# A change to a kernel

A Trainium2 kernel in raw Bass. Each change is traced through the code before it is run; then its result is given, and at the end why.

## The inputs

From the reference program:

~~~python
kernel_name = 'mk_metaformer_d2_conv_nhwc128_3f5a04'
~~~

The reference program's inputs, by name, type and shape:

~~~text
x: float32 [32, 56, 56, 128]
L0_conv_rpb_table: float32 [169, 4]
L0_conv_w_qkv: float32 [384, 128]
L0_conv_w_proj: float32 [128, 128]
L0_conv_b_proj: float32 [128]
L0_ffn_router_w: float32 [128, 8]
L0_ffn_router_b: float32 [8]
L0_ffn_expert_w: float32 [8, 128, 128]
L0_ffn_expert_b: float32 [8, 128]
L1_conv_Wf: float32 [128, 260]
L1_conv_bf: float32 [260]
L1_conv_k0: float32 [3, 3, 1, 128]
L1_conv_k1: float32 [5, 5, 1, 128]
L1_conv_k2: float32 [7, 7, 1, 128]
L1_conv_Wh: float32 [128, 128]
L1_conv_bh: float32 [128]
L1_conv_gamma: float32 [128]
L1_conv_beta: float32 [128]
L1_conv_Wp: float32 [128, 128]
L1_conv_bp: float32 [128]
L1_ffn_W: float32 [128, 128]
L1_ffn_V: float32 [128, 128]
L1_ffn_gamma: float32 [128]
L1_ffn_beta: float32 [128]
~~~

## The kernel

This version passes the check below. Parts that the changes do not touch are left out, as marked.

~~~python
from contextlib import ExitStack
import concourse.bass as bass
from concourse import mybir
F32 = mybir.dt.float32
ALU = mybir.AluOpType
ACT = mybir.ActivationFunctionType
AX = mybir.AxisListType
P = 128
C = 128
IMG = 56
PIX = IMG * IMG
WS = 7
SHIFT = 3
WTOK = WS * WS
HEADS = 4
# ... lines 16 to 18 left out
BANK = 512
MANY = 1 << 20
class Step:
    def __init__(self, loop, unroll, off):
        self.loop, self.unroll, self.off = loop, unroll, off
        self.is_static = isinstance(loop, int)
    def __add__(self, k):
        return Step(self.loop, self.unroll, self.off + k)
    def __sub__(self, k):
        return self + -k
    def val(self, scale=1, plus=0):
        return self.loop * (self.unroll * scale) + (self.off * scale + plus)
    def slot(self, n):
        assert self.unroll % n == 0
        return self.off % n
    def turn(self, n, scale=1, plus=0):
        return self.loop * (self.unroll // n * scale) + (self.off // n * scale + plus)
# ... lines 36 to 48 left out
def hold(eng, sem, value, ticks):
    eng.wait_ge(sem, value)
    eng.sem_inc(ticks, 1)
class Stage:
    def __init__(self, nc, name):
        self.nc, self.name, self.ctx, self.used = nc, name, ExitStack(), []
    def sb(self, name, shape):
        return self.ctx.enter_context(self.nc.sbuf_tensor(f"{self.name}_{name}", shape, F32))
    def ps(self, name, shape):
        return self.ctx.enter_context(self.nc.psum_tensor(f"{self.name}_{name}", shape, F32))
    def sem(self, name):
        self.used.append(self.ctx.enter_context(self.nc.semaphore(f"{self.name}_{name}")))
        return self.used[-1]
    def sems(self, name, n):
        return [self.sem(f"{name}{i}") for i in range(n)]
    def clear(self):
        with self.nc.Block() as block:
            @block.gpsimd
            def _(pool):
# ... lines 68 to 72 left out
def dram(ap, offset, dims):
    return bass.AP(ap.tensor, offset, [list(d) for d in dims])
def row_to_all(ap, n, offset=0):
    return dram(ap, offset, [(0, P), (1, n)])
def attention_stage(nc, B, x_win, w_qkv_t, w_proj_t, b_proj, rpb_rev, shift_mask, ident, x1):
    N = B * 8
    PAIRS, W = 4, 8
    SCALE = float(HD) ** -0.5
    EPS = 1e-6
    U = 8
    S = Stage(nc, "att")
    with S.ctx:
# ... lines 85 to 97 left out
        xnT = S.sb("xnT", [C, W * WTOK])
# ... lines 99 to 114 left out
        ticks = S.sem("ticks")
# ... lines 116 to 147 left out
        def _(sp):
# ... lines 149 to 151 left out
            SIDE = 2 * WS - 1
            for h in range(HEADS):
                for r1 in range(WS):
                    off = h * SIDE * SIDE + (WS - 1 - r1) * SIDE + WS - 1
                    sp.dma_start(dram(rel_dram, (h * WTOK + r1 * WS) * WTOK, [(WS, WS), (WTOK, WS), (1, WS)]),
                                 dram(rpb_rev, off, [(SIDE, WS), (-1, WS), (1, WS)])).then_inc(rel_spread, 16)
            sp.wait_ge(rel_spread, 16 * HEADS * WS)
            sp.wait_ge(rel_zero, 1)
            for base in (0, 64):
                sp.dma_start(relb[base:base + WTOK, :, :],
                             dram(rel_dram, 0, [(WTOK, WTOK), (WTOK * WTOK, HEADS), (1, WTOK)])).then_inc(rel_in, 16)
# ... lines 163 to 168 left out
            def step(n, first, last):
# ... lines 170 to 177 left out
                for odd in range(2):
                    for part in range(2):
                        at = part * IMG * 28 * C + n.off % 8 * WTOK * 4 * C + odd * C
# ... lines 181 to 189 left out
        def _(pool):
# ... lines 191 to 197 left out
            def norm(n):
# ... lines 199 to 204 left out
                pool.sem_inc(ticks, 1)
# ... lines 206 to 212 left out
            def step(n, first, last):
# ... lines 214 to 216 left out
                if last < -2:
                    if first >= 2:
                        pool.wait_ge(xT_out, n.val(1, -1))
                        pool.sem_inc(ticks, 1)
# ... lines 221 to 223 left out
        def _(act):
# ... lines 225 to 230 left out
            def qk(n):
                act.wait_ge(f1_full, n.val(2, 1))
                act.activation(qT[:], pf[:, 1, 0:W * WTOK], ACT.Copy, scale=SCALE).then_inc(q_out, 1)
# ... lines 234 to 238 left out
            def probs_by_key(n):
                for half in range(2):
                    act.wait_ge(turned[half], n.val(1, 1))
                    copy(prT[:, half, :, :].rearrange("t q i -> t (q i)"), pb[:, half, :]).then_inc(prT_out[half], 1)
# ... lines 243 to 270 left out
        def _(dve):
# ... lines 272 to 283 left out
            def layer_stats(n):
                a, s = n.slot(4), n.slot(8)
                dve.wait_ge(x_in[s], n.turn(8, 32, 32))
# ... lines 287 to 320 left out
            def step(n, first, last):
# ... lines 322 to 326 left out
                if last < -3:
                    if first >= 1:
                        dve.wait_ge(normed, n.val())
                        dve.sem_inc(ticks, 1)
# ... lines 331 to 338 left out
        def _(pe):
# ... lines 340 to 342 left out
            def turn(n, first):
                pe.wait_ge(normed, n.val(1, 1))
                if first >= 1:
                    pe.wait_ge(k_out, n.val())
                for t in range(PAIRS):
                    ins = pe.transpose(pf[:, 0, t * P:(t + 1) * P], xn[:, n.slot(4), t, :], idn[:])
                ins.then_inc(f0_full, 1)
            def qk(n, first):
# ... lines 351 to 353 left out
                pe.matmul(pf[:, 1, 0:W * WTOK], wqkv[:, 0:C], xnT[:], start=True, stop=True).then_inc(f1_full, 1)
                pe.matmul(pf[:, 0, 0:W * WTOK], wqkv[:, C:2 * C], xnT[:], start=True, stop=True).then_inc(f0_full, 1)
# ... lines 356 to 375 left out
            def turn_probs(n, first):
# ... lines 377 to 379 left out
                for half in range(2):
                    if half == 1 and first >= 1:
                        hold(pe, x1_ready, n.val(), ticks)
                    for pair in range(PAIRS):
                        at = pair * HEADS + 2 * half
                        ins = pe.transpose(pb[:, half, pair * P:(pair + 1) * P],
                                           pr[:, at:at + 2, :].rearrange("p h j -> p (h j)"), idn[:])
                    ins.then_inc(turned[half], 1)
            def attend(n):
# ... lines 389 to 391 left out
                for w in range(W):
                    pair, i0 = w // 2, (w % 2) * 64
# ... lines 394 to 429 left out
def expert_stage(nc, B, x1, router_w, router_b, expert_w, expert_b, erank, ident, x2, kernels, gvec_dram, group_dram, rows_dram):
# ... lines 431 to 434 left out
    E = EXPERTS
# ... lines 436 to 439 left out
    U = 4
    S = Stage(nc, "moe")
    with S.ctx:
# ... lines 443 to 455 left out
        xnT = S.sb("xnT", [C, 2, T, P])
# ... lines 457 to 459 left out
        one = S.sb("one", [P, 2, T, E])
        best = S.sb("best", [P, 2, T])
        top = S.sb("top", [P, 2, T])
        gap = S.sb("gap", [P, T])
        share = S.sb("share", [P, 2, T])
        part = S.sb("part", [P, 2, T, E])
# ... lines 466 to 475 left out
        ticks = S.sem("ticks")
# ... lines 477 to 498 left out
        def _(sp):
            for dst, src in ((idn[:], ident), (wr[:], router_w), (wr_last[:], row_to_all(router_w, E, (C - 1) * E)),
                             (we[:], dram(expert_w, 0, [(C, C), (C * C, E), (1, C)])),
                             (we_last[:], dram(expert_w, (C - 1) * C, [(0, C), (C * C, E), (1, C)])), (rank[:], erank)):
                sp.dma_start(dst, src).then_inc(const_in, 16)
            sp.wait_ge(centred, 2)
            sp.dma_start(wr[C - 1:C, :], dram(router_b, 0, [(E, 1), (1, E)])).then_inc(const_in, 16)
            sp.dma_start(we[C - 1:C, :, :], dram(expert_b, 0, [(E * C, 1), (C, E), (1, C)])).then_inc(const_in, 16)
# ... lines 507 to 509 left out
            def taps(first, last):
# ... lines 511 to 516 left out
                if first == 3:
                    sp.wait_ge(gvec_out, 16)
                    sp.dma_start(dram(group_dram, 0, [(G_ALL, 2 * QUAD), (1, G_ALL)]),
                                 dram(gvec_dram, 0, [(G_ALL, 2 * QUAD), (1, G_ALL)])).then_inc(group_in, 16)
# ... lines 521 to 540 left out
        def _(pool):
# ... lines 542 to 545 left out
            def scale(n, first):
# ... lines 547 to 587 left out
        def _(act):
            def front(n, first):
                if first >= 1:
                    act.wait_ge(expert_done[0], n.val(T, -T))
                    act.sem_inc(ticks, 1)
                for b, (t0, t1) in enumerate(HALVES):
                    act.wait_ge(turned[b], n.val(1, 1))
                    act.activation(xnT[:, n.slot(2), t0:t1, :], px[:, b, 0:(t1 - t0) * P], ACT.Copy).then_inc(xT_out[b], 1)
# ... lines 596 to 602 left out
            def shares(n):
                act.wait_ge(routing, n.val(ROUTE_OPS, GAP_READY))
                act.activation(share[:, 0, :], gap[:], ACT.Sigmoid, scale=-1.0)
                act.activation(share[:, 1, :], gap[:], ACT.Sigmoid).then_inc(shares_ready, 1)
            def pick(n, t, first):
                b = (n.off * T + t) % 2
                if first >= 1 or t >= 2:
                    act.wait_ge(paired_ready, n.val(T, t - 1))
                    act.sem_inc(ticks, 1)
# ... lines 612 to 636 left out
        def _(dve):
# ... lines 638 to 658 left out
            def wide(x):
# ... lines 660 to 767 left out
        def _(pe):
            pe.wait_ge(const_in, CONSTS + BIASES)
            def turn(n, first):
                hold(pe, normed_act, n.val(1, 1), ticks)
                pe.wait_ge(normed, n.val(TP, TP))
                for b, (t0, t1) in enumerate(HALVES):
                    if first >= 1:
                        pe.wait_ge(xT_out[b], n.val())
                    for t in range(t0, t1):
                        ins = pe.transpose(px[:, b, (t - t0) * P:(t - t0 + 1) * P], xn[:, n.slot(2), t, :], idn[:])
                    ins.then_inc(turned[b], 1)
# ... lines 779 to 785 left out
            def experts(n, t, first):
                b = (n.off * T + t) % 2
                for half in (1, 0):
# ... lines 789 to 793 left out
                    pe.matmul(pe_out[:, b, half, :], xnT[:, n.slot(2), t, :],
                              we[:, half * 4:half * 4 + 4, :].rearrange("d e c -> d (e c)"), start=True, stop=True)\
                        .then_inc(expert_done[half], 1)
            def step(n, first, last):
                if first == 0:
                    turn(n, 0)
                    logits(n, 0)
                for t in range(T):
                    experts(n, t, first)
                    if last < -1:
                        if t == 0:
                            turn(n + 1, 1)
                        if t == 1:
                            logits(n + 1, 1)
            run_steps(pe, N, U, step, 4)
# ... lines 809 to 815 stand in the diff
G_LEN = tuple(P - 1 + P * b for b in BLOCKS)
G_OFF = (0, G_LEN[0], G_LEN[0] + G_LEN[1])
G_ALL = sum(G_LEN)
TILES = 28
GRP = 4
PART = 2 * IMG
def load_quads(eng, dst, src, n, sem):
    for half in range(2):
        for row, real, rows in ((0, SHIFT, 48), (48, SHIFT + 48, 5), (IMG - SHIFT, 0, SHIFT)):
            p0 = half * IMG + real
            eng.dma_start(dst[p0:p0 + rows, :, :].rearrange("p k c -> p (k c)"),
                          dram(src, n.val(PIX * C, (half * IMG + row) * TILES * C), [(TILES * C, rows), (1, TILES * C)]))\
               .then_inc(sem, 16)
def quad_columns(g):
    at = g + SHIFT
# ... lines 831 to 833 left out
def focal_input_stage(nc, B, x2, Wf, bf, ident, q, c0, gates):
    EPS = 1e-6
    OUT = 2 * C + 4
    NG = TILES // GRP
    N = B * NG
    U = 2 * NG
# ... lines 840 to 842 left out
    S = Stage(nc, "foc")
    with S.ctx:
        idn = S.sb("idn", [P, P])
        wf = S.sb("wf", [C, OUT])
        wlast = S.sb("wlast", [C, OUT])
# ... lines 848 to 850 left out
        mv = S.sb("mv", [PART, 7, GRP, 2])
        rstd = S.sb("rstd", [PART, 7, GRP])
        nmean = S.sb("nmean", [PART, 7, GRP])
# ... lines 854 to 861 stand in the diff
        ticks = S.sem("ticks")
        const_in, centred, filled = S.sem("const_in"), S.sem("centred"), S.sem("filled")
        x_in = S.sems("x_in", 2)
# ... lines 865 to 868 left out
        c_made, c_read, g_read = S.sem("c_made"), S.sem("c_read"), S.sem("g_read")
        q_out, c_out, g_out = S.sems("q_out", 2), S.sems("c_out", 2), S.sems("g_out", 2)
        block = S.block()
# ... lines 872 to 879 stand in the diff
                sp.dma_start(dst, src).then_inc(const_in, 16)
            sp.wait_ge(centred, 1)
            sp.dma_start(wf[C - 1:C, :], dram(bf, 0, [(OUT, 1), (1, OUT)])).then_inc(const_in, 16)
# ... lines 883 to 886 left out
            def step(n, first, last):
                m, c = image(n)
                s = m.slot(2)
                if first == 0:
                    for k in range(2):
                        load_quads(sp, xin[:, k, :, :], x2, m + k, x_in[k])
                    load_freed(m + 2, n.val(1, NG))
                if c == NG - 3 and last < -2 * NG - 3:
                    load_freed(m + 3, n.val(1, NG + 3))
                if c < NG - 1:
# ... lines 897 to 914 stand in the diff
            pool.memset(halfneg[:], -0.5).then_inc(filled, 1)
            pool.memset(xn[:], 1.0).then_inc(filled, 1)
            pool.memset(xnT[:], 0.0).then_inc(filled, 1)
            pool.wait_ge(filled, 3)
            def scale(n):
# ... lines 920 to 946 left out
        def _(act):
            act.wait_ge(filled, 3)
            def norm(n, first):
# ... lines 950 to 954 left out
                for t in range(HERE, GRP):
                    ins = act.activation(xn[:, n.slot(2), t, 0:C - 1], xin[:, m.slot(2), GRP * c + t, 0:C - 1], ACT.Identity,
                                         bias=nmean[:, a, t:t + 1], scale=rstd[:, a, t:t + 1])
                ins.then_inc(normed_act, 1)
            def query(n, first):
                m, c = image(n)
                if c == 0 and first >= 2 * NG:
                    hold(act, q_out[m.slot(2)], m.turn(2, 16), ticks)
                hold(act, q_made, n.val(1, 1), ticks)
                at = c * ROWS8 * IMG
                act.activation(qs[:, m.slot(2), at:at + ROWS8 * IMG], pq[:, n.slot(2), 0:ROWS8 * IMG], ACT.Copy).then_inc(q_read, 1)
            def context(n, first):
                m, c = image(n)
# ... lines 968 to 980 stand in the diff
                        norm(n + k, k)
                query(n, first)
                if last < -9:
                    norm(n + 9, first + 9)
                context(n, first)
            run_steps(act, N, U, step, AHEAD)
        @block.vector
        def _(dve):
            dve.wait_ge(const_in, CONSTS)
            dve.tensor_tensor(wf[:], wf[:], wlast[:], ALU.subtract).then_inc(centred, 1)
# ... lines 991 to 1012 left out
                dve.scalar_tensor_tensor(out=nmean[:, a, :], in0=mv[:, a, :, 0], scalar=-1.0, in1=rstd[:, a, :],
                                         op0=ALU.mult, op1=ALU.mult).then_inc(nmean_done, 1)
            def spread(n, first):
# ... lines 1016 to 1022 stand in the diff
                for h0, hn, k0, kn, at in quad_columns(c):
                    at += h0 * EVEN + k0 * WS
                    last_col = at + (hn - 1) * EVEN + (kn - 1) * WS
                    to = xnT[:, s, 1:1 + IMG, at:last_col + 1:WS] if last_col > at else xnT[:, s, 1:1 + IMG, at:at + 1]
                    ins = dve.tensor_copy(to.rearrange("p r (h k) -> p h k r", h=hn), rows[:, h0:h0 + hn, k0:k0 + kn, :])
# ... lines 1028 to 1048 left out
        def _(pe):
            pe.wait_ge(const_in, CONSTS + BIASES)
            def turn(n, first):
                hold(pe, normed, n.val(1, 1), ticks)
                hold(pe, normed_act, n.val(1, 1), ticks)
                if first >= 2:
                    hold(pe, xT_out, n.val(1, -1), ticks)
                for t in range(GRP):
                    ins = pe.transpose(px[:, n.slot(2), t * PART:(t + 1) * PART], xn[:, n.slot(2), t, :], idn[0:PART, 0:PART])
                ins.then_inc(turned, 1)
            def query(n, first):
                m, c = image(n)
                if c == 0:
                    hold(pe, xT_out, m.val(NG, NG), ticks)
                if first >= 2:
                    hold(pe, q_read, n.val(1, -1), ticks)
                pe.matmul(pq[:, n.slot(2), 0:ROWS8 * IMG].rearrange("p (r w) -> p r w", w=IMG), wf[:, 0:C],
# ... lines 1066 to 1080 stand in the diff
                        turn(n + k, k)
                query(n, first)
                context(n, first)
                if last < -8:
                    turn(n + 8, first + 8)
            run_steps(pe, N, U, step, AHEAD)
T_ALL = P * sum(BLOCKS)
T_OFF = (0, P * BLOCKS[0], P * (BLOCKS[0] + BLOCKS[1]))
def load_taps(eng, gvec, kernels, sem):
    for k, size in enumerate(TAPS):
        r = size // 2
        at = G_OFF[k] + P - 1 + FURTHEST[k] - r * ROW - r
        for row in range(size):
            eng.dma_start(gvec[:, at + row * ROW:at + row * ROW + size],
                          dram(kernels[k], row * size, [(size * size, C), (1, size)])).then_inc(sem, 16)
def expand_taps(eng, group_dram, rows_dram, s, sem):
    for k, blocks in enumerate(BLOCKS):
        eng.dma_start(dram(rows_dram, s * QUAD * P * T_ALL + T_OFF[k], [(P * T_ALL, QUAD), (T_ALL, P), (1, P * blocks)]),
                      dram(group_dram, s * QUAD * G_ALL + G_OFF[k] + P - 1,
                           [(G_ALL, QUAD), (-1, P), (1, P * blocks)])).then_inc(sem, 16)
def convolution_stage(nc, B, c0, gates, gap_mask, ctx_all, gvec_dram, group_dram, rows_dram):
    N = C
    HALF = B // 2
    U = 8
    PER = QUAD
    AHEAD = 4
    S = Stage(nc, "conv")
    with S.ctx:
        ones = S.sb("ones", [P, P])
# ... lines 1110 to 1116 stand in the diff
        g1 = S.sb("g1", [P, B, EVEN])
        g2 = S.sb("g2", [P, B, EVEN])
        g3 = S.sb("g3", [P, B, EVEN])
        pooled = S.sb("pooled", [P, B])
        glob = S.sb("glob", [P, B])
        out = S.sb("out", [P, 2, B, PER, EVEN])
        pc = [S.ps(f"pc{k}", [P, 2, BANK]) for k in range(3)]
        pm = S.ps("pm", [P, BANK])
        ticks = S.sem("ticks")
        zeroed = S.sem("zeroed")
        const_in = S.sem("const_in")
        rows_made = S.sems("rows_made", 2)
        group_in, toep_in, c0_in = S.sems("group_in", 2), S.sems("toep_in", 2), S.sems("c0_in", 2)
        convolved = S.sems("convolved", 3)
        activated = S.sems("activated", 3)
        gated1, gated2, gated3 = S.sem("gated1"), S.sem("gated2"), S.sem("gated3")
        pooled_part, averaged, glob_ready = S.sem("pooled_part"), S.sem("averaged"), S.sem("glob_ready")
        summed, gglob, summed_glob = S.sem("summed"), S.sem("gglob"), S.sem("summed_glob")
        combined = S.sem("combined")
# ... lines 1136 to 1141 stand in the diff
            sp.dma_start(gap[:], gap_mask).then_inc(const_in, 16)
            def make_rows(g):
                s = g.slot(2)
                sp.dma_start(dram(group_dram, s * PER * G_ALL, [(G_ALL, PER), (1, G_ALL)]),
                             dram(gvec_dram, g.val(PER * G_ALL), [(G_ALL, PER), (1, G_ALL)])).then_inc(group_in[s], 16)
                hold(sp, group_in[s], g.turn(2, 16), ticks)
                expand_taps(sp, group_dram, rows_dram, s, rows_made[s])
# ... lines 1149 to 1155 stand in the diff
                sp.dma_start(toep[:, s, :, :], dram(rows_dram, s * PER * P * T_ALL, [(T_ALL, P), (P * T_ALL, PER), (1, T_ALL)]))\
                  .then_inc(toep_in[s], 16)
            def step(n, first, last):
                if n.off % PER != PER - 1:
                    return
                g = Step(n.loop, U // PER, n.off // PER)
                if first < PER:
                    load(g, 0)
                    load(g + 1, 1)
                if last + 1 < -2 * PER + 1:
                    hold(sp, toep_in[g.slot(2)], g.turn(2, 16, 16), ticks)
# ... lines 1167 to 1173 left out
            for s in range(2):
                sp.wait_ge(stored[s], 16 * (NG // 2))
        @block.gpsimd
        def _(pool):
            pool.memset(ones[:], 1.0).then_inc(zeroed, 1)
            pool.wait_ge(const_in, 32)
            def step(n, first, last):
                pool.wait_ge(activated[1], n.val(1, 1))
                if first >= 1:
                    pool.sem_inc(ticks, 1)
                    pool.wait_ge(combined, n.val())
                pool.tensor_tensor(g2[:], c2[:, n.slot(2), :, :], gate[:, 1, :, :], ALU.mult).then_inc(gated2, 1)
            run_steps(pool, N, U, step, AHEAD)
        @block.scalar
# ... lines 1188 to 1218 stand in the diff
                    act.sem_inc(ticks, 1)
                    act.wait_ge(gglob, n.val())
# ... lines 1221 to 1237 stand in the diff
            dve.wait_ge(const_in, 32)
            def products(n, first):
                s = n.slot(2)
                dve.wait_ge(activated[2], n.val(1, 1))
                dve.tensor_reduce(pooled[:], c3[:, s, :, :], AX.X, ALU.add).then_inc(pooled_part, 1)
                if first >= 1:
                    dve.wait_ge(combined, n.val())
                dve.tensor_tensor(g3[:], c3[:, s, :, :], gate[:, 2, :, :], ALU.mult).then_inc(gated3, 1)
                dve.wait_ge(gated3, n.val(1, 1))
                dve.sem_inc(ticks, 1)
                dve.wait_ge(gated1, n.val(1, 1))
                dve.tensor_tensor(g3[:], g3[:], g1[:], ALU.add).then_inc(summed, 1)
            def first_gate(n, first):
                dve.wait_ge(activated[0], n.val(1, 1))
                if first >= 1:
                    dve.sem_inc(ticks, 1)
                    dve.wait_ge(summed_glob, n.val())
                dve.tensor_tensor(g1[:], c1[:, n.slot(4), :, :], gate[:, 0, :, :], ALU.mult).then_inc(gated1, 1)
            def combine(n, first):
# ... lines 1257 to 1259 left out
                dve.sem_inc(ticks, 1)
# ... lines 1261 to 1266 left out
                if first >= 2 * PER and n.off % PER == 0:
                    dve.sem_inc(ticks, 1)
                    dve.wait_ge(stored[s], g.turn(2, 16))
                dve.sem_inc(ticks, 1)
                dve.wait_ge(gated2, n.val(1, 1))
                dve.tensor_tensor(out[:, s, :, n.off % PER, :], g3[:], g2[:], ALU.add).then_inc(combined, 1)
# ... lines 1273 to 1276 left out
                    first_gate(n, first)
                    products(n, first)
            run_steps(dve, N + 1, U, step, AHEAD)
# ... lines 1280 to 1308 stand in the diff
                    pe.wait_ge(glob_ready, n.val())
                    pe.sem_inc(ticks, 1)
# ... lines 1311 to 1328 stand in the diff
    EPS, EPS_T = 1e-3, 1e-5
    NG = TILES // GRP
    ROWS8 = IMG // NG
    COLS8 = ROWS8 * IMG
    N = B * NG
    U = 2 * NG
    AHEAD = 14
    PIECES = 17
    S = Stage(nc, "mod")
    with S.ctx:
# ... lines 1339 to 1351 left out
        cin = S.sb("cin", [TOK, 2, C, EVEN])
# ... lines 1353 to 1370 left out
        ticks = S.sem("ticks")
# ... lines 1372 to 1386 left out
        def _(sp):
            for dst, src in ((idn[:], ident), (wh[:], Wh), (wp[:], Wp), (bpr[:], row_to_all(bp, C)),
                             (gcol[:], dram(gamma, 0, [(1, C), (1, 1)])), (bcol[:], dram(beta, 0, [(1, C), (1, 1)])),
                             (hcol[:], dram(bh, 0, [(1, C), (1, 1)]))):
                sp.dma_start(dst, src).then_inc(const_in, 16)
            def load_cq(m):
# ... lines 1393 to 1399 left out
                sp.dma_start(qT[:, s, :], dram(q, m.val(PIX), [(B * PIX, C), (1, PIX)])).then_inc(q_in[s], 16)
            def store(n):
                m, c = image(n)
                s = m.slot(2)
                for h0, hn, k0, kn, at in quad_columns(c):
                    for h in range(h0, h0 + hn):
                        col = at + h * EVEN + k0 * WS
                        sp.dma_start(dram(x3, m.val(PIX * C, col * C), [(IMG * C, IMG), (WS * C, kn), (1, C)]),
                                     xin[h * IMG:(h + 1) * IMG, s, GRP * c + k0:GRP * c + k0 + kn, :]).then_inc(x3_out[s], 16)
# ... lines 1409 to 1431 left out
        def _(pool):
# ... lines 1433 to 1440 left out
            def add_bias(n):
                m, c = image(n)
                if c == 0:
                    pool.wait_ge(x_in[m.slot(2)], m.turn(2, 16 * 6, 16 * 6))
# ... lines 1445 to 1464 left out
        def _(act):
            act.wait_ge(const_in, CONSTS)
            act.wait_ge(filled, 6)
            def context_out(n, first):
# ... lines 1469 to 1471 left out
                act.activation(cT[:, n.slot(2), :], pt[:, 0:COLS8], ACT.Copy).then_inc(cT_out, 1)
            def square(n):
                m, c = image(n)
                rows = slice(c * ROWS8, (c + 1) * ROWS8)
                hold(act, gated, n.val(1, 1), ticks)
                act.activation(sq[:, m.slot(2), :, :, rows], yT[:, m.slot(2), :, :, rows], ACT.Square).then_inc(squared, 1)
# ... lines 1478 to 1504 left out
            act.activation(gout[:], pg[:, 0:C + 1], ACT.Copy).then_inc(gram_copied, 1)
        @block.vector
        def _(dve):
# ... lines 1508 to 1514 left out
            def gate(n, first):
# ... lines 1516 to 1523 left out
                rows = slice(c * ROWS8, (c + 1) * ROWS8)
# ... lines 1525 to 1603 left out
        def _(pe):
# ... lines 1605 to 1665 left out
def recurrent_stage(nc, B, x3, gram, W, w_t, v_t, gamma, beta, ident, out):
# ... lines 1667 to 1669 left out
    SUB = 4
    TT = TC // SUB
    ROWS = TT * B
    EPS, EPS_T = 1e-5, 1e-5
    COUNT = float(B * PIX)
    U = 4
    S = Stage(nc, "rec")
    with S.ctx:
# ... lines 1678 to 1708 left out
        ticks = S.sem("ticks")
# ... lines 1710 to 1720 left out
        def column(t):
            at = (t % SUB) * ROWS + (t // SUB) * B
            return slice(at, at + B)
        @block.sync
        def _(sp):
            for dst, src in ((idn[:], ident), (wnat[:], W), (wt[:], w_t), (vt[:], v_t), (gr[:], gram),
                             (gcol[:], dram(gamma, 0, [(1, C), (1, 1)])), (bcol[:], dram(beta, 0, [(1, C), (1, 1)]))):
                sp.dma_start(dst, src).then_inc(const_in, 16)
            def move(tensor, n, tile, part, sem):
# ... lines 1730 to 1750 left out
        def _(pool):
# ... lines 1752 to 1781 left out
        def _(act):
            def step(n, first, last):
                a = n.slot(2)
                for t in range(TC):
                    cs = column(t)
                    if t == 0 and first >= 2:
                        act.wait_ge(y_turned, n.val(1, -1))
                        act.sem_inc(ticks, 1)
                    act.wait_ge(added, n.val(TC, t + 1))
                    act.activation(yT[:, a, cs], ph[:, a, cs], ACT.Sigmoid).then_inc(moved, 1)
            run_steps(act, N, U, step)
        @block.vector
        def _(dve):
# ... lines 1795 to 1819 left out
            def layer_stats(n):
                a, s = n.slot(2), n.slot(4)
                dve.wait_ge(x_in[s], n.turn(4, 16 * TT, 16 * TT))
# ... lines 1823 to 1831 left out
            def finish(n, first):
                if first >= 2:
                    dve.wait_ge(stored[n.slot(2)], n.turn(2, 16 * TT))
                    dve.sem_inc(ticks, 1)
# ... lines 1836 to 1856 left out
        def _(pe):
# ... lines 1858 to 1874 left out
            def drive(n, piece):
                if piece == 0:
                    pe.wait_ge(xT_out, n.val(1, 1))
                cs = slice(piece * ROWS, (piece + 1) * ROWS)
# ... lines 1879 to 1890 left out
            def add(n, cs, before):
                for r in range(0, C, 32):
                    ins = pe.matmul(ph[r:r + 32, n.slot(2), cs], vt[:, r:r + 32], before, start=False, stop=True,
                                    skip_group_check=True)
                ins.then_inc(added, 1)
            def step(n, first, last):
# ... lines 1897 to 1902 left out
                for t in range(TC):
                    cs = column(t)
# ... lines 1905 to 1925 left out
            run_steps(pe, N, U // 2, step)
def metaformer_program(nc, B, a):
    def scratch(name, *shape):
        return nc.dram_tensor(name, shape, F32).ap()
    x1 = scratch("x1", B * PIX, C)
# ... lines 1931 to 1937 stand in the diff
    taps = scratch("gvec_dram", C, G_ALL), scratch("group_dram", 2, QUAD, G_ALL), scratch("rows_dram", 2, QUAD, P, T_ALL)
    attention_stage(nc, B, a["x_windows"], a["w_qkv_t"], a["w_proj_t"], a["b_proj"], a["rpb_rev"],
                    a["shift_mask"], a["ident"], x1)
    expert_stage(nc, B, x1, a["router_w"], a["router_b"], a["expert_w"], a["expert_b"], a["erank"], a["ident"], x2,
                 [a["k0"], a["k1"], a["k2"]], *taps)
    focal_input_stage(nc, B, x2, a["Wf"], a["bf"], a["ident"], q, c0, gates)
    convolution_stage(nc, B, c0, gates, a["gap_mask"], ctx_all, *taps)
# ... lines 1945 to 1948 left out
def _shape_constants(np):
    tok = np.arange(WTOK)
    row, col = tok // WS, tok % WS
    shift = np.zeros((P, 2, 4, WTOK), np.float32)
    for last_band in range(2):
        for w in range(8):
            part = (row >= WS - SHIFT) * last_band * 2 + (col >= WS - SHIFT) * (w == 7)
# ... lines 1956 to 1973 left out
    B = x.shape[0]
# ... lines 1975 to 2010 left out
~~~

## The check

Each version is built for the chip and then run in the instruction-level simulator with its race detector on. The run must end, and the outputs must be finite and agree with the reference within bounds. A version can fail by a data race, a semaphore race, a deadlock, NaN or inf, wrong values, a read of memory that it has not written, or a refusal by the build. The simulator fills memory that was never written with NaN and refuses most reads of bytes that still belong to an earlier tile. The race detector takes semaphore waits and drains, with what follows from them, as order. Queue order serves between TensorE's matmuls and transposes, except in the row-tile case below; on another engine it does not order a compute instruction's write after an earlier compute instruction's read, whatever the distance. It also counts as data races, when nothing orders them, two engines on one PSUM bank and 32-partition quadrant, reads included; two matmuls from different row tiles of one tiling mode into one bank and quadrant; and two Pool instructions in which different Q7 cores both read or both write the same 16 partitions, the cores being counted from each operand's start partition. A wait on an engine's compute instruction covers its earlier compute instructions. Most reads of SBUF or PSUM bytes last written under another tensor's name are refused, padding included.

## Change 1, to the kernel above

~~~diff
--- before.py
+++ after.py
@@ -809,7 +809,6 @@
 ROW = 64
 QUAD = 4
 GROUPS = C // QUAD
-ODD = IMG // 2 + 1
 EVEN = IMG // 2
 BLOCKS = (2, 3, 4)
 FURTHEST = (64, 128, 192)
@@ -854,8 +853,8 @@
         xn = S.sb("xn", [PART, 2, GRP, C])
         xnT = S.sb("xnT", [C, 2, IMG + 2, ROW])
         qs = S.sb("qs", [C, 2, PIX])
-        cs = S.sb("cs", [P, 2, C, ODD])
-        gs = S.sb("gs", [P, 2, 4, ODD])
+        cs = S.sb("cs", [P, 2, C, EVEN])
+        gs = S.sb("gs", [P, 2, 4, EVEN])
         px = S.ps("px", [P, 2, BANK])
         pq = S.ps("pq", [P, 2, BANK])
         py = S.ps("py", [P, 2, GRP, BANK // 2])
@@ -872,8 +871,6 @@
         CONSTS, BIASES = 16 * 3, 16
         def image(n):
             return Step(n.loop, 2, n.off // NG), n.off % NG
-        def pair_groups(c):
-            return [(c, GRP * c, GRP)] + ([(NG, GRP * NG, 1)] if c == NG - 1 else [])
         @block.sync
         def _(sp):
             for dst, src in ((idn[:], ident), (wf[:], Wf), (wlast[:], row_to_all(Wf, OUT, (C - 1) * OUT))):
@@ -897,18 +894,17 @@
                     return
                 hold(sp, q_read, n.val(1, 1), ticks)
                 sp.dma_start(dram(q, m.val(PIX), [(B * PIX, C), (1, PIX)]), qs[:, s, :]).then_inc(q_out[s], 16)
-                hold(sp, c_read, m.val(NG + 1, NG + 1), ticks)
-                sp.dma_start(dram(c0, m.val(C * ODD), [(B * C * ODD, P), (1, C * ODD)]),
+                hold(sp, c_read, n.val(1, 1), ticks)
+                sp.dma_start(dram(c0, m.val(C * EVEN), [(B * C * EVEN, P), (1, C * EVEN)]),
                              cs[:, s, :, :].rearrange("p c j -> p (c j)")).then_inc(c_out[s], 16)
-                hold(sp, g_read, m.val(NG + 1, NG + 1), ticks)
-                for half, j0 in ((0, 0), (1, 1)):
-                    sp.dma_start(dram(gates, m.val(EVEN, half * ROW * 4 * B * EVEN), [(4 * B * EVEN, ROW), (B * EVEN, 4), (1, EVEN)]),
-                                 gs[(1 - half) * ROW:(2 - half) * ROW, s, :, j0:j0 + EVEN]).then_inc(g_out[s], 16)
+                hold(sp, g_read, n.val(1, 1), ticks)
+                sp.dma_start(dram(gates, m.val(EVEN), [(4 * B * EVEN, P), (B * EVEN, 4), (1, EVEN)]),
+                             gs[:, s, :, :]).then_inc(g_out[s], 16)
             run_steps(sp, N, U, step, 4 * NG)
             for s in range(2):
                 images = (B + 1 - s) // 2
                 sp.wait_ge(c_out[s], 16 * images)
-                sp.wait_ge(g_out[s], 32 * images)
+                sp.wait_ge(g_out[s], 16 * images)
                 sp.wait_ge(q_out[s], 16 * images)
         @block.gpsimd
         def _(pool):
@@ -968,13 +964,13 @@
                 s = m.slot(2)
                 if c == 0 and first >= 2 * NG:
                     hold(act, c_out[s], m.turn(2, 16), ticks)
-                    hold(act, g_out[s], m.turn(2, 32), ticks)
-                for i, j, jn in pair_groups(c):
-                    hold(act, c_made, m.val(NG + 1, i + 1), ticks)
-                    act.activation(cs[:, s, :, j:j + jn].rearrange("p c j -> p j c"), py[:, i % 2, 0:jn, 0:C], ACT.Copy)\
-                       .then_inc(c_read, 1)
-                    act.activation(gs[:, s, :, j:j + jn].rearrange("p l j -> p j l"), py[:, i % 2, 0:jn, C:C + 4], ACT.Copy)\
-                       .then_inc(g_read, 1)
+                    hold(act, g_out[s], m.turn(2, 16), ticks)
+                hold(act, c_made, n.val(1, 1), ticks)
+                j = GRP * c
+                act.activation(cs[:, s, :, j:j + GRP].rearrange("p c j -> p j c"), py[:, n.slot(2), :, 0:C], ACT.Copy)\
+                   .then_inc(c_read, 1)
+                act.activation(gs[:, s, :, j:j + GRP].rearrange("p l j -> p j l"), py[:, n.slot(2), :, C:C + 4], ACT.Copy)\
+                   .then_inc(g_read, 1)
             def step(n, first, last):
                 if first == 0:
                     for k in range(9):
@@ -1016,7 +1012,7 @@
                 m, c = image(n)
                 s = m.slot(2)
                 if c == 0 and first >= 2 * NG:
-                    hold(dve, c_made, m.val(NG + 1, -NG - 1), ticks)
+                    hold(dve, c_made, m.val(NG, -NG), ticks)
                     hold(dve, q_made, m.val(NG, -NG), ticks)
                 hold(dve, turned, n.val(1, 1), ticks)
                 rows = px[:, n.slot(2), 0:GRP * PART].rearrange("p (k h r) -> p h k r", k=GRP, h=2)
@@ -1066,15 +1062,14 @@
                           xnT[:, m.slot(2), 1 + c * ROWS8:1 + (c + 1) * ROWS8, 0:IMG], start=True, stop=True).then_inc(q_made, 1)
             def context(n, first):
                 m, c = image(n)
-                for i, j0, jn in pair_groups(c):
-                    if first >= 2 or i >= 2:
-                        hold(pe, c_read, m.val(NG + 1, i - 1), ticks)
-                        hold(pe, g_read, m.val(NG + 1, i - 1), ticks)
-                    for j in range(jn):
-                        r = 2 * (j0 + j)
-                        ins = pe.matmul(py[:, i % 2, j, 0:C + 4], xnT[:, m.slot(2), r:r + 2, :].rearrange("p r w -> p (r w)"),
-                                        wf[:, C:OUT], start=True, stop=True)
-                    ins.then_inc(c_made, 1)
+                if first >= 2:
+                    hold(pe, c_read, n.val(1, -1), ticks)
+                    hold(pe, g_read, n.val(1, -1), ticks)
+                for j in range(GRP):
+                    r = 1 + 2 * (GRP * c + j)
+                    ins = pe.matmul(py[:, n.slot(2), j, 0:C + 4], xnT[:, m.slot(2), r:r + 2, :].rearrange("p r w -> p (r w)"),
+                                    wf[:, C:OUT], start=True, stop=True)
+                ins.then_inc(c_made, 1)
             def step(n, first, last):
                 if first == 0:
                     for k in range(8):
@@ -1110,7 +1105,7 @@
         gap = S.sb("gap", [P, 1])
         gate = S.sb("gate", [P, 4, B, EVEN])
         toep = S.sb("toep", [P, 2, PER, T_ALL])
-        cin = S.sb("cin", [P, 2, B, PER, ODD])
+        cin = S.sb("cin", [P, 2, B, PER, EVEN])
         c1 = S.sb("c1", [P, 4, B, EVEN])
         c2 = S.sb("c2", [P, 2, B, EVEN])
         c3 = S.sb("c3", [P, 2, B, EVEN])
@@ -1136,6 +1131,10 @@
         stored = S.sems("stored", 2)
         block = S.block()
         NG = N // PER
+        def images(half):
+            return slice(half * HALF, (half + 1) * HALF)
+        def image_pairs(bank, half):
+            return bank[:, half, 0:HALF * EVEN].rearrange("p (b i) -> p b i", i=EVEN)
         @block.sync
         def _(sp):
             sp.dma_start(gate[:], gates).then_inc(const_in, 16)
@@ -1149,7 +1148,7 @@
             def load(g, first):
                 s = g.slot(2)
                 sp.dma_start(cin[:, s, :, :, :].rearrange("p b c j -> p b (c j)"),
-                             dram(c0, g.val(PER * ODD), [(B * C * ODD, P), (C * ODD, B), (1, PER * ODD)]))\
+                             dram(c0, g.val(PER * EVEN), [(B * C * EVEN, P), (C * EVEN, B), (1, PER * EVEN)]))\
                   .then_inc(c0_in[s], 16)
                 if first >= 2:
                     hold(sp, rows_made[s], g.turn(2, 48), ticks)
@@ -1188,31 +1187,40 @@
         def _(act):
             act.wait_ge(zeroed, 1)
             act.wait_ge(const_in, 32)
-            def gelu(k, n, first):
-                dst, slots = (c1, c2, c3)[k], (4, 2, 2)[k]
-                act.wait_ge(convolved[k], n.val(1, 1))
-                if first >= slots:
+            def gelu1(n, first):
+                act.wait_ge(convolved[0], n.val(1, 1))
+                if first >= 4:
                     act.sem_inc(ticks, 1)
-                    act.wait_ge((gated1, gated2, gated3)[k], n.val(1, 1 - slots))
-                    if k < 2:
-                        act.sem_inc(ticks, 1)
-                        act.wait_ge(convolved[k + 1], n.val(1, 1 - slots))
-                    else:
-                        act.sem_inc(ticks, 1)
-                        act.wait_ge(pooled_part, n.val(1, -1))
+                    act.wait_ge(gated1, n.val(1, -3))
+                    act.sem_inc(ticks, 1)
+                    act.wait_ge(convolved[1], n.val(1, -3))
                 for half in range(2):
-                    b = slice(half * HALF, (half + 1) * HALF)
-                    if k < 2:
-                        ins = act.activation(dst[:, n.slot(slots), b, :],
-                                             pc[k][:, half, 0:HALF * EVEN].rearrange("p (b i) -> p b i", i=EVEN),
-                                             ACT.Gelu, scale=gap[:])
-                        continue
-                    pairs = pc[k][:, half, 0:HALF * ODD].rearrange("p (b i) -> p b i", i=ODD)
-                    for row in range(2):
-                        at, to = (1 - row) * ROW, row * ROW
-                        ins = act.activation(dst[to:to + ROW, n.slot(slots), b, :], pairs[at:at + ROW, :, row:row + EVEN],
-                                             ACT.Gelu, scale=gap[at:at + ROW, :])
-                ins.then_inc(activated[k], 1)
+                    ins = act.activation(c1[:, n.slot(4), images(half), :], image_pairs(pc[0], half), ACT.Gelu, scale=gap[:])
+                ins.then_inc(activated[0], 1)
+            def gelu2(n, first):
+                act.wait_ge(convolved[1], n.val(1, 1))
+                if first >= 2:
+                    act.sem_inc(ticks, 1)
+                    act.wait_ge(gated2, n.val(1, -1))
+                    act.sem_inc(ticks, 1)
+                    act.wait_ge(convolved[2], n.val(1, -1))
+                for half in range(2):
+                    ins = act.activation(c2[:, n.slot(2), images(half), :], image_pairs(pc[1], half), ACT.Gelu, scale=gap[:])
+                ins.then_inc(activated[1], 1)
+            def gelu3_plain(n, first):
+                act.wait_ge(convolved[2], n.val(1, 1))
+                if first >= 2:
+                    act.sem_inc(ticks, 1)
+                    act.wait_ge(gated3, n.val(1, -1))
+                    act.sem_inc(ticks, 1)
+                    act.wait_ge(pooled_part, n.val(1, -1))
+                act.activation(c3[:, n.slot(2), images(0), :], image_pairs(pc[2], 0), ACT.Gelu, scale=gap[:])
+            def gelu3_swapped(n):
+                for row in range(2):
+                    at, to = (1 - row) * ROW, row * ROW
+                    ins = act.activation(c3[to:to + ROW, n.slot(2), images(1), :], image_pairs(pc[2], 1)[at:at + ROW],
+                                         ACT.Gelu, scale=gap[at:at + ROW, :])
+                ins.then_inc(activated[2], 1)
             def average(n, first):
                 act.wait_ge(averaged, n.val(1, 1))
                 if first >= 1:
@@ -1221,17 +1229,19 @@
                 act.activation(glob[:], pm[:, 0:B], ACT.Gelu, scale=1.0 / PIX).then_inc(glob_ready, 1)
             def step(n, first, last):
                 if first == 0:
-                    gelu(0, n, 0)
-                    gelu(0, n + 1, 1)
-                    gelu(1, n, 0)
+                    gelu1(n, 0)
+                    gelu1(n + 1, 1)
+                    gelu2(n, 0)
                 if last < -3:
-                    gelu(0, n + 2, first + 2)
-                if last < -2:
-                    gelu(1, n + 1, first + 1)
+                    gelu1(n + 2, first + 2)
                 if first >= 1:
                     average(n - 1, first - 1)
                 if last < -1:
-                    gelu(2, n, first)
+                    gelu3_plain(n, first)
+                if last < -2:
+                    gelu2(n + 1, first + 1)
+                if last < -1:
+                    gelu3_swapped(n)
             run_steps(act, N + 1, U, step, AHEAD)
         @block.vector
         def _(dve):
@@ -1280,29 +1290,57 @@
         @block.tensor
         def _(pe):
             pe.wait_ge(zeroed, 1)
-            def convolve(k, n, first, group_first):
+            LOW, HIGH, ALL = (0, ROW), (ROW, P), (0, P)
+            def block_of(k, n, half, away, rows=ALL, outs=ALL, start=False):
                 g = Step(n.loop, U // PER, n.off // PER)
-                ch, s = n.off % PER, g.slot(2)
-                if k == 0 and ch == 0:
+                s, ch = g.slot(2), n.off % PER
+                tile = (cin[:, s, :, ch, :], c1[:, n.slot(4), :, :], c2[:, n.slot(2), :, :])[k]
+                at = T_OFF[k] + FURTHEST[k] - P * away
+                (r0, r1), (m0, m1) = rows, outs
+                i0, i1 = max(0, -away), min(EVEN, EVEN - away)
+                w = toep[r0:r1, s, ch, at + m0:at + m1]
+                if k == 2 and half == 1:
+                    m0, m1 = ROW - m0, ROW - m0 + ROW
+                return pe.matmul(image_pairs(pc[k], half)[m0:m1, :, i0:i1], w,
+                                 tile[r0:r1, images(half), i0 + away:i1 + away], start=start, stop=(rows != ALL), skip_group_check=True)
+            def ready(k, n, first):
+                g = Step(n.loop, U // PER, n.off // PER)
+                s = g.slot(2)
+                if k == 0 and n.off % PER == 0:
                     hold(pe, c0_in[s], g.turn(2, 16, 16), ticks)
                     hold(pe, toep_in[s], g.turn(2, 16, 16), ticks)
                 if k > 0:
                     hold(pe, activated[k - 1], n.val(1, 1), ticks)
                 if first >= 1:
                     pe.wait_ge(activated[k], n.val())
-                blocks, wide = BLOCKS[k], (EVEN, EVEN, ODD)[k]
-                had = (ODD, EVEN, EVEN)[k]
-                tile = (cin[:, s, :, ch, :], c1[:, n.slot(4), :, :], c2[:, n.slot(2), :, :])[k]
-                order = [blocks // 2] + [i for i in range(blocks) if i != blocks // 2]
-                for blk in order:
-                    w = toep[:, s, ch, T_OFF[k] + blk * P:T_OFF[k] + (blk + 1) * P]
-                    away = blocks - 1 - blk - (0, 1, 2)[k]
-                    i0, i1 = max(0, -away), min(wide, had - away)
-                    for half in range(2):
-                        b = slice(half * HALF, (half + 1) * HALF)
-                        ins = pe.matmul(pc[k][:, half, 0:HALF * wide].rearrange("p (b i) -> p b i", i=wide)[:, :, i0:i1],
-                                        w, tile[:, b, i0 + away:i1 + away],
-                                        start=(blk == order[0]), stop=(blk == order[-1]), skip_group_check=True)
+            def centre(k, n, first):
+                ready(k, n, first)
+                for half in range(2):
+                    block_of(k, n, half, 0, start=True)
+            def middle_plain(n, first):
+                ready(2, n, first)
+                for away in (0, 1, -1):
+                    block_of(2, n, 0, away, start=(away == 0))
+            def middle_swapped(n):
+                for away in (0, 1, -1):
+                    for outs in (LOW, HIGH):
+                        block_of(2, n, 1, away, outs=outs, start=(away == 0))
+            def four(crossed, straight):
+                (k, n, half, far), (j, m, part, low, high) = crossed, straight
+                block_of(k, n, half, -far, HIGH, LOW)
+                block_of(j, m, part, low, LOW, HIGH if j == 2 else LOW)
+                second = block_of(j, m, part, high, HIGH, LOW if j == 2 else HIGH)
+                first = block_of(k, n, half, far, LOW, HIGH)
+                return first, second
+            def whole(k, n, first):
+                centre(k, n, first)
+                for half in range(2):
+                    if k == 0:
+                        block_of(0, n, half, -1, HIGH, LOW)
+                        ins = block_of(0, n, half, 1, LOW, HIGH)
+                    else:
+                        for away in (-1, 1):
+                            ins = block_of(1, n, half, away)
                 ins.then_inc(convolved[k], 1)
             def average(n, first):
                 if first >= 1:
@@ -1311,18 +1349,38 @@
                 pe.wait_ge(pooled_part, n.val(1, 1))
                 pe.matmul(pm[:, 0:B], ones[:], pooled[:], start=True, stop=True).then_inc(averaged, 1)
             def step(n, first, last):
-                if first == 0:
-                    convolve(0, n, 0, 0)
-                    convolve(0, n + 1, 1, 0)
-                    convolve(1, n, 0, 0)
-                if last < -3:
-                    convolve(0, n + 2, first + 2, 0)
-                if last < -2:
-                    convolve(1, n + 1, first + 1, 0)
+                has1, has2, has3 = last < -3, last < -2, last < -1
+                if first == 0:
+                    whole(0, n, 0)
+                    whole(0, n + 1, 1)
+                    whole(1, n, 0)
+                if has1:
+                    centre(0, n + 2, first + 2)
+                if has2:
+                    centre(1, n + 1, first + 1)
+                if has1:
+                    four((0, n + 2, 0, 1), (1, n + 1, 0, -1, 1))
+                    made1, _ = four((0, n + 2, 1, 1), (1, n + 1, 1, -1, 1))
+                    made1.then_inc(convolved[0], 1)
+                elif has2:
+                    for half in range(2):
+                        block_of(1, n + 1, half, -1, LOW, LOW)
+                        block_of(1, n + 1, half, 1, HIGH, HIGH)
+                if has3:
+                    middle_plain(n, first)
                 if first >= 1:
                     average(n - 1, first - 1)
-                if last < -1:
-                    convolve(2, n, first, 0)
+                if has3:
+                    middle_swapped(n)
+                if has2:
+                    four((1, n + 1, 0, 1), (1, n + 1, 1, 1, -1))
+                    _, made3 = four((2, n, 0, 2), (2, n, 1, 2, -2))
+                    made3.then_inc(convolved[2], 1)
+                    made2, _ = four((1, n + 1, 1, 1), (1, n + 1, 0, 1, -1))
+                    made2.then_inc(convolved[1], 1)
+                elif has3:
+                    made3, _ = four((2, n, 0, 2), (2, n, 1, 2, -2))
+                    made3.then_inc(convolved[2], 1)
             run_steps(pe, N + 1, U, step, AHEAD)
 def focal_output_stage(nc, B, ctx_all, q, x2, Wh, bh, gamma, beta, Wp, bp, ident, x3, gram):
     TOK = PART
@@ -1931,7 +1989,7 @@
     x2 = scratch("x2", B * PIX, C)
     x3 = scratch("x3", B * PIX, C)
     q = scratch("q", C, B * PIX)
-    c0 = scratch("c0", P, B, C, ODD)
+    c0 = scratch("c0", P, B, C, EVEN)
     gates = scratch("gates", P, 4, B, EVEN)
     ctx_all = scratch("ctx_all", GROUPS, P, B, QUAD, EVEN)
     gram = scratch("gram", C, C + 1)
~~~

### Trace

1. Hunks in order.
   - Constants: `ODD` goes.
   - Focal buffers: `cs` and `gs` shrink to `EVEN` = 28.
   - `pair_groups` goes.
   - Focal sync: waits on `c_read` and `g_read` become `n.val(1, 1)`. The two gate DMAs become one, so `g_out` counts 16 per image.
   - Focal scalar `context`: one group of 4 per step, slot `n.slot(2)` of `py`.
   - Focal vector `spread`: `c_made` count becomes `m.val(NG, -NG)`.
   - Focal tensor `context`: rows start at `1 + 2*(GRP*c + j)`.
   - Convolution: `cin` shrinks, and the helpers `images` and `image_pairs` are added.
   - Convolution scalar: `gelu` splits into `gelu1`, `gelu2`, `gelu3_plain` and `gelu3_swapped`.
   - Convolution tensor: `convolve` becomes `block_of`, `centre`, `four` and others, with 64-row and 64-column tiles over the banks of `pc[0..2]`.
   - DRAM `c0` shrinks.

2. Focal counts. `context` now increments `c_made`, `c_read` and `g_read` once per step, so 7 per image. For image 2, `spread` waits for `c_made` >= 2*7-7 = 7, which is image 0 finished; slot 0 of `xnT` was last read there. Sync at c = 6 of image 0 waits for `c_read` >= 7. The tensor engine at step 2 waits for `c_read` >= 1, the earlier reader of `py` slot 0. These close by arithmetic.

3. Focal rows. At c = 0, j = 0, r = 1, so rows 1:3. At c = 6, j = 3, r = 1+2*27 = 55, so rows 55:57. These are the image rows 1 to 56 of `xnT`, and `query` at c = 0 has already waited `hold(pe, xT_out, m.val(NG, NG), ticks)` for the whole image. `cs` columns 4c to 4c+3 fill 28. The `g_out` waits use 16 in the scalar engine and in the final wait, matching one DMA.

4. Layout downstream. The partition halves are now image rows 2i and 2i+1. The `cin` load takes `PER*EVEN` contiguous elements of `c0`, consistent with the `cs` store. `gates` in DRAM keeps its plain order, and the old swap in the store goes with the old offset.

5. Do the weight slices stay in range? `at = T_OFF[k] + FURTHEST[k] - P * away`.
   - k = 0: away 0 gives columns 64:192. Away 1 with `HIGH` gives -64+64 = 0 to 64. Away -1 with `LOW` gives 192:256 of 256.
   - k = 2: away 2 with `HIGH` gives 0:64, and away -2 with `LOW` gives 448:512 of 512.
   - k = 1: away -1 gives 256:384 of 384.
   
   All are in range. The old k = 1 column was 128*blk with away = 1-blk, the same number.

6. Is every needed product present for k = 1? With radius 2 pixel rows, each half needs low-to-low and high-to-high at away ±1, high-to-low at -1 and low-to-high at +1. For half 0 the first `four` gives low-to-low at -1 and high-to-high at +1. The first later one gives high-to-low at -1 and low-to-high at +1, and the last gives low-to-low at +1 and high-to-high at -1. Half 1 gets the same six. The arithmetic is complete. `centre` with `start=True` covers all 28 columns, so later partial columns accumulate on set bits.

7. The swapped half. For k = 2, half 1, `m0, m1 = ROW - m0, ROW - m0 + ROW` puts outputs `LOW` on partitions 64:128 and `HIGH` on 0:64. `gelu3_swapped` reads `at = (1 - row) * ROW` into `to = row * ROW`, undoing that. The scalar reads start at 0 or 64 with `gap` at the same start.

8. Within one `four`, do row tiles share a bank and quadrant? The crossed pair writes partitions 0:64 from high rows and 64:128 from low rows of one bank. The straight pair writes 0:64 from low rows and 64:128 from high rows of another bank. No quadrant of a bank gets both row tiles inside one call.

9. Which instruction carries each increment? `four` issues crossed(-far), straight(low), then `second = block_of(j, m, part, high, ...)`, then `first = block_of(k, n, half, far, LOW, HIGH)`, and returns `first, second`. So `first` is the fourth and last instruction, and `second` is the third.
   - `made1, _` carries the fourth, the last write of `pc[0]`.
   - `made2, _` carries the fourth of the final call; the straight half-0 writes come before it.
   - `_, made3 = four((2, n, 0, 2), (2, n, 1, 2, -2))` carries the third, the high-row product into `pc[2]` half 1.
   
   The fourth is then `block_of(2, n, 0, 2, LOW, HIGH)`, an accumulating write to `pc[2]` half 0, partitions 64:128, issued after the instruction that increments `convolved[2]`.

10. Does anything else order that fourth write before its reader? At step 0, `gelu3_plain` waits `act.wait_ge(convolved[2], n.val(1, 1))`, that is 1, met by the third. With first = 0 there is no other wait. It then reads `image_pairs(pc[2], 0)` over all 128 partitions. The next wait on a later tensor instruction, `convolved[1]` in `gelu2`, follows that read on the scalar queue. A middle trip, n = 5, adds `gated3` >= 4 and `pooled_part` >= 4, both about item 3, and neither covers the write. Only the last item takes `made3, _`, where the carrier is the fourth. A wait on the third covers earlier instructions, not the later one, which also sits on another row tile. The suspicion holds: write and read of one bank and quadrants, unordered.

11. A second place: `pc[1]` half 0, partitions 0:64, is written from high rows by the crossed part of the `four` before `made3`, and from low rows by the straight part of the last `four`. Between them stand only the 64-row matmuls of the k = 2 call, with no semaphore wait. The Trainium skill leaves synchronising different row tiles on one bank to software. This is a further bank conflict, though eight instructions of distance may make it rarer in time.

12. Could a hang come first? The tensor engine in a step needs `activated[0]`, `activated[1]` and `activated[2]` from scalar work of earlier steps. The scalar order `gelu1`, `average`, `gelu3_plain`, `gelu2`, `gelu3_swapped` matches the order of `convolved[0]`, `averaged`, `convolved[2]`, `convolved[1]`. No cycle shows.

13. Reuse of `c1` and `c2`: `gelu1` waits for `convolved[1]` at n-3, past the `made2` of item n-4. `gelu2` waits for `convolved[2]` at n-1; the unreported fourth matmul also reads `c2` there, a step or more older.

14. Weighing. Counts, layout and arithmetic hold. The increment of `convolved[2]` on the third of four matmuls leaves a later write to `pc[2]` half 0 unordered with `gelu3_plain`, from the first item of the stage on every schedule. The row-tile conflict in `pc[1]` is of the same class. The forecast is a data race in PSUM.

Verdict before the run: it fails with a data race (chance of passing: 6 in 100).

### Result

The version failed with a data race.

~~~text
PsumBankConflict: PSUM bank conflict (core 0): PE WRITE(conv_pc1) and the earlier PE WRITE(conv_pc1) both use PSUM bank 2, partitions 0-31, and nothing orders them: the earlier instruction is PE instruction #30264 and engine PE is only synchronized with PE instructions through #30258. PSUM collision: two Tensor Engine matmuls from different row tiles (stationary operands at SBUF partitions 0 and 64, tiling mode 64x64) write the same PSUM bank quadrant (partitions 0-63 and 0-63) without ordering. The PE array runs different row tiles of one tiling mode concurrently; on trn2 this is NRT error 1004 (PSUM_COLLISION) at 4 or more fp32 columns per matmul and silently wrong sums at 1-2 columns.
Prior Instruction I-16661 :  PE Matmult out=[dt.float32@conv_pc1_set+1:[[1024, 64], [28, 16], [1, 27]]] in=[dt.float32@conv_c1_set+896:[[3584, 64], [28, 16], [1, 27]], dt.float32@conv_toep_set+1664:[[9216, 64], [1, 64]]] start_tensor_calc=False stop_tensor_calc=True tile_size=(64, 64) tile_position=(0, 0) 
Current Instruction I-16679 :  PE Matmult out=[dt.float32@conv_pc1_set+1:[[1024, 64], [28, 16], [1, 27]]] in=[dt.float32@conv_c1_set+230272:[[3584, 64], [28, 16], [1, 27]], dt.float32@conv_toep_set+591488:[[9216, 64], [1, 64]]] start_tensor_calc=False stop_tensor_calc=True tile_size=(64, 64) tile_position=(64, 0) 
~~~

## Trying a fix

The message names two 64x64 writes to `conv_pc1` half 0, partitions 0-63, item 1. Toeplitz offset 1664 is 1152 + 512, so both are away -1. Prior, rows 0: straight low block of the first `four`. Current, rows 64: first crossed block of `four((1, n + 1, 0, 1), (1, n + 1, 1, 1, -1))`. Between them PE only waits for `activated[1]` >= 1, which covers item 0. Step 11 names this row-tile conflict for a later pair: that call against the last `four`. The new `step` set off both by splitting `pc[1]` over row tiles. With the matmuls in this order, a repair needs two completion waits or explicit drains, before the crossed call and before the last `four`; waiting there keeps the packing. Separately, step 10 holds: `_, made3` signals before the last `pc[2]` write.

~~~diff
--- before.py
+++ after.py
@@ -1124,4 +1124,5 @@
         group_in, toep_in, c0_in = S.sems("group_in", 2), S.sems("toep_in", 2), S.sems("c0_in", 2)
         convolved = S.sems("convolved", 3)
+        tiled = S.sem("tiled")
         activated = S.sems("activated", 3)
         gated1, gated2, gated3 = S.sem("gated1"), S.sem("gated2"), S.sem("gated3")
@@ -1361,10 +1362,12 @@
                 if has1:
                     four((0, n + 2, 0, 1), (1, n + 1, 0, -1, 1))
-                    made1, _ = four((0, n + 2, 1, 1), (1, n + 1, 1, -1, 1))
+                    made1, straight = four((0, n + 2, 1, 1), (1, n + 1, 1, -1, 1))
                     made1.then_inc(convolved[0], 1)
                 elif has2:
                     for half in range(2):
                         block_of(1, n + 1, half, -1, LOW, LOW)
-                        block_of(1, n + 1, half, 1, HIGH, HIGH)
+                        straight = block_of(1, n + 1, half, 1, HIGH, HIGH)
+                if has2:
+                    straight.then_inc(tiled, 1)
                 if has3:
                     middle_plain(n, first)
@@ -1374,7 +1377,10 @@
                     middle_swapped(n)
                 if has2:
-                    four((1, n + 1, 0, 1), (1, n + 1, 1, 1, -1))
-                    _, made3 = four((2, n, 0, 2), (2, n, 1, 2, -2))
+                    hold(pe, tiled, n.val(2, 1), ticks)
+                    crossed, _ = four((1, n + 1, 0, 1), (1, n + 1, 1, 1, -1))
+                    crossed.then_inc(tiled, 1)
+                    made3, _ = four((2, n, 0, 2), (2, n, 1, 2, -2))
                     made3.then_inc(convolved[2], 1)
+                    hold(pe, tiled, n.val(2, 2), ticks)
                     made2, _ = four((1, n + 1, 1, 1), (1, n + 1, 0, 1, -1))
                     made2.then_inc(convolved[1], 1)
~~~

Each step with `has2` raises `tiled` twice, so counts 2n+1 and 2n+2 separate the three groups of `pc[1]` writes by row tile; `pc[0]` and `pc[2]` keep one row tile per quadrant. Both waits look only at earlier tensor instructions, so no cycle arises. `made3` now sits on the last `pc[2]` write. The remaining risk is a fault in left-out lines or wrong values that the early stop hid, along with the one added semaphore; both seem small. Chance of passing: 85 in 100.

The patched version passed the check.

The run confirms that ordering the row-tile groups of `pc[1]` removes the conflict; the patched version was not run on a chip. The two waits cure the fault on real completions and leave the tile packing as it was. They give up any overlap between the matmuls up to the counted one and the tensor work behind each wait. Moving `made3` to the last write closes the gap of step 10, though no run tested that hunk alone.

## Why change 1 failed

The message and the Trainium skill's page "PSUM — Partial Sum Buffer" give the rule: matmuls from different row tiles of one tiling mode must not write one bank and quadrant unordered. Before the change, `convolve` used all 128 rows in every matmul, so there were no row tiles and queue order served. The change made both a low-row and a high-row 64x64 tile write `pc[1]` half 0, partitions 0-63, with no wait that covers the first of them. Whether these two would overlap on a chip, with 15 matmuls between them, nine of them full-row, is not settled.

The second fault has its own rule: a wait on a tensor instruction covers the earlier ones, not the one issued after it.

The trace in hindsight. Partly the right cause. The main finding, step 9's increment of `convolved[2]` on the third matmul, was not the fault reported, though the printed code supports it. The patched version removes it with `made3, _`. Whether the checker would also have reported it was not run.

Step 11 came close: the right bank, quadrants and rule, but the pair formed by a later `four`. It missed the earlier straight block, which step 6 had listed. Its words "Between them stand only the 64-row matmuls of the k = 2 call" are false: eight matmuls stand between, four of them from that call, three from the first call and one from the last. In the patched version `hold(pe, tiled, n.val(2, 2), ticks)` orders that later pair. Step 8 is true but covers a single call.

To carry over. When matmuls are split into row tiles that write one bank, list every write to each bank quadrant, across calls and across steps, and look for an order by completion wherever the row tile changes within one tiling mode.
